# A change to a kernel

A Trainium2 kernel in raw Bass. Each change is traced through the code before it is run; then its result is given, and at the end why.

## The inputs

From the reference program:

~~~python
kernel_name = 'mk_flamingo_gated_d2_seqx_r8_927d6c'
~~~

The reference program's inputs, by name, type and shape:

~~~text
x: float32 [2, 512, 128]
ctx_1024: float32 [2, 154, 128]
g_xattn: float32 [2]
g_ffn: float32 [2]
L0_xattn_Wq: float32 [128, 1024]
L0_xattn_Wk: float32 [128, 1024]
L0_xattn_Wv: float32 [128, 1024]
L0_xattn_Wo: float32 [1024, 128]
L0_xattn_bo: float32 [128]
L0_xattn_q_gamma: float32 [64]
L0_xattn_q_beta: float32 [64]
L0_xattn_k_gamma: float32 [64]
L0_xattn_k_beta: float32 [64]
L0_ffn_w_router: float32 [8, 128]
L0_ffn_w_gate: float32 [256, 128]
L0_ffn_w_down: float32 [8, 128, 256]
L1_xattn_fm_w: float32 [8, 8]
L1_xattn_fm_b: float32 [8]
L1_xattn_fc_w: float32 [128, 256]
L1_xattn_fc_b: float32 [128]
L1_ffn_Wr: float32 [128, 8]
L1_ffn_br: float32 [8]
L1_ffn_W1: float32 [8, 128, 512]
L1_ffn_b1: float32 [8, 512]
L1_ffn_W2: float32 [8, 512, 128]
L1_ffn_b2: float32 [8, 128]
~~~

## The kernel

This version passes the check below. Parts that the changes do not touch are left out, as marked.

~~~python
from contextlib import ExitStack
import numpy as np
import concourse.bass as bass
from concourse import mybir
ALU = mybir.AluOpType
ACT = mybir.ActivationFunctionType
AX = mybir.AxisListType
F32 = mybir.dt.float32
F16 = mybir.dt.float16
BF16 = mybir.dt.bfloat16
U32 = mybir.dt.uint32
P = 128
B, N, D = 2, 512, 128
M = 154
KA, KC, KCP = 128, 26, 32
KW = KA + KCP
TB = N // P
T = B * TB
NH, HD = 16, 64
G = 4
NG = NH // G
GT = B * NG
EPS = 1e-5
# ... lines 24 to 26 left out
FD = 16
R1 = 32
NB = (N * B + E1 * (P - 1)) // P
WS = 64.0
ROWW = 2 * D + 1
ROW = {}
# ... lines 33 to 37 left out
ROWS = _at
def build(nc, x_d, out_d, rows_d, ident_d, tri_d, ctx_d, wq_d, wk_d, wv_d, wo_d, cols_d, fmq_d, unused_d,
          wgate_d, wdown_d, wrouter_d, fcw_d, wr_d, w1_d, b1_d, w2_d, b2_d):
    with ExitStack() as ctx:
        def sb(name, shape, dt=F32):
            return ctx.enter_context(nc.sbuf_tensor(name, shape, dt))
        def sem(name):
            return ctx.enter_context(nc.semaphore(name))
        pay = sb("pay", [P, T, ROWW])
        x = pay[:, :, D:2 * D]
        rows = sb("rows", [P, ROWS])
# ... lines 49 to 64 left out
        def row(name):
            a, b = ROW[name]
            return rows[:, a:b]
# ... lines 68 to 137 left out
        u2 = spare[:, 1024:1536].rearrange("p (i r) -> p i r", r=R1)
        kc = spare[:, 1536:2560].rearrange("p (i n) -> p i n", i=GT)
        rs1 = sb("rs1", [P, N // R1])
        w1f = stage[:, 0:2048].rearrange("p (z v n) -> p z v n", z=2, v=2)
        w1s = big[:, 0:E1 * 2048].rearrange("p (e v n) -> p e v n", e=E1, v=2)
        kT_flat = kT[:].rearrange("p w b h k -> p (w b h k)")
        xs_rows = work[:, 0:NB * ROWW].rearrange("p (b d) -> p b d", b=NB)
        ys_rows = work[:, NB * ROWW:NB * (ROWW + D)].rearrange("p (b d) -> p b d", b=NB)
        xsT = kT_flat[:, 0:2 * NB * P].rearrange("p (v n) -> p v n", v=2)
        hT = kT_flat[:, 2 * NB * P:2 * NB * P + 4 * 2 * F1].rearrange("p (z v n) -> p z v n", z=4, v=2)
        h32 = stage[:, 1024:3072].rearrange("p (z n) -> p z n", z=4)
        ids_i = sb("ids_i", [P, NB], U32)
        oh8 = sb("oh8", [E1, NB], F16)
        b2hl = sb("b2hl", [E1, 2, D], F16)
        e8 = sb("e8", [P, 6, 8])
        e88 = sb("e88", [P, 8, 8])
        slots = sb("slots", [P, T])
        slots_i = sb("slots_i", [P, T], U32)
        bexp = sb("bexp", [P, 2, NB])
        bexp_i = sb("bexp_i", [1, NB], U32)
        boh = sb("boh", [P, NB, E1])
        b1w = e_flat[:, 2 * T * D:2 * T * D + NB * HC1 * E1].rearrange("p (b c e) -> p b c e", b=NB, c=HC1)
        b1s = sb("b1s", [P, NB, HC1])
        xs_d = nc.dram_tensor("sorted_tokens", (NB * P, ROWW), F32, kind="Internal").ap()
        ps = ctx.enter_context(nc.psum_tensor("ps", [P, 8, 512], F32))
        dma = {n: sem("ld_" + n) for n in ("x", "rows", "ident", "tri", "ctx", "wq", "wk", "wv",
                                           "wo", "small", "wdown", "wgate", "fcw", "fmq", "ctx2")}
        dma_e = [sem(f"ld_expert{r}") for r in range(2)]
        s_wg = sem("ffn0_weights_split")
        s_xf = sem("ln_f32")
        s_rt = sem("router_logits")
        s_gm = sem("gate_shifted")
        s_ge = sem("gate_exps")
        s_mk = sem("masks")
        s_cum = sem("mask_cumulated")
        s_hp = sem("hidden0_in_psum")
        s_hs = sem("hidden0_silu")
        s_h0 = sem("hidden0_hi")
        s_l0 = sem("hidden0_lo")
        s_y0 = sem("experts0_in_psum")
        s_yw = sem("experts0_weighted")
        s_x0 = sem("ffn0_added")
        s_fb = sem("feature_biases")
        s_zv = sem("value_features_in_psum")
        s_zb = sem("value_features_biased")
        s_kz = sem("key_blocks_zeroed")
        s_vz = sem("value_blocks_set")
        s_fv = sem("value_features")
        s_zk = sem("key_features_in_psum")
# ... lines 187 to 239 left out
        s_ly = sem("ln_rsqrt")
        s_xn = sem("ln_out")
        s_xt = sem("ln_transposed")
        s_xhi = sem("ln_hi")
        s_xlo = sem("ln_lo")
        s_proj = sem("projection_in_psum")
        s_sqr = sem("squares")
        s_ss = sem("square_sums")
        s_ry = sem("head_rsqrt")
        s_km = sem("keys_normalised")
        s_km2 = sem("keys_doubled")
        s_vh = sem("values_hi")
        s_vl = sem("values_lo")
        s_kt = sem("keys_transposed")
        s_kf = sem("keys_f32")
        s_kh = sem("keys_hi")
        s_kl = sem("keys_lo")
        s_qn = sem("queries_normalised")
        s_qh = sem("queries_hi")
        s_ql = sem("queries_lo")
        s_ones = sem("constant_columns")
        s_vz0 = sem("value_tables_set")
        s_mz = sem("maxima_table_zeroed")
        s_fin = sem("out_stored")
        s_qt = sem("queries_transposed")
        s_qea = sem("queries_out_act")
        s_qed = sem("queries_out_dve")
        s_s1 = sem("scores_for_max")
        s_mx = sem("maxima")
        s_mt = sem("maxima_transposed")
        s_md = sem("maxima_in_stacks")
        s_s2 = sem("scores")
        s_e = sem("exps")
        s_eh = sem("exps_hi")
        s_el = sem("exps_lo")
        s_pv = sem("weighted_values")
        s_st = sem("sums_transposed")
        s_o0 = sem("heads_normalised")
        s_wo = sem("attention_projected")
        s_mv = sem("ln_statistics")
        s_bo = sem("bias_added")
        s_x = sem("residual_updated")
        JOBS = (("kv", 0), ("kv", 1), ("q", 0), ("q", 1), ("q", 2), ("q", 3), ("kv", 2), ("kv", 3),
                ("q", 4), ("q", 5), ("q", 6), ("q", 7))
        NJ = len(JOBS)
        KTJOB = (3, 4, 5, 6, 9, 10, 11, 12)
        PROJ = []
        for _n in range(NJ):
            kind, i = JOBS[_n]
            PROJ.append(("k" if kind == "kv" else "q", i))
            if _n and JOBS[_n - 1][0] == "kv":
                PROJ.append(("km", JOBS[_n - 1][1]))
            if kind == "kv":
                PROJ.append(("v", i))
        def tail_values(part, b, j):
            lo = R1 * j
            return vcb0[lo:lo + KC, part, NG * b:NG * b + NG, :, lo:lo + R1]
        def tail_of(pv, j):
            return pv.rearrange("p (g j) (a d) -> p g j a d", j=G, a=2)[R1 * j:R1 * j + KC, :, j]
        def job_of(what, i):
            return JOBS.index(("q" if what == "q" else "kv", i))
        def pair(n):
            b = 2 * (n % 3)
            return ps[:, b:b + 2, :]
        def pair_of(what, i):
            return pair(PROJ.index((what, i)))
        q_stack = qs.rearrange("p t h a d -> p t h (a d)")
        def groups():
            return range(-2, GT + 1)
        def where(g, j):
            return G * g + j, g // NG, G * (g % NG) + j
        def q_bank(g, half):
            return 4 if g == 0 and half else 5
        SLOTS = (0, 1, 2, G, 3)
        SL = len(SLOTS)
        def s_bank(n):
            return 2 + n % 2
        def attention_pe(pe):
# ... lines 318 to 365 left out
            def summed(g):
                pe.wait_ge(s_el, SL * (g + 1))
                if g:
                    pe.wait_ge(s_st, g)
                for part, e in enumerate((eh, el)):
                    for j in range(G):
                        pe.matmul(ps[R1 * j:R1 * j + R1, 4, :], ones16[:], e[:, g % 2, j, :], start=(part == 0), stop=False,
                                  tile_position=(0, R1 * j))
                for part, e in enumerate((eh, el)):
                    last = pe.matmul(ps[:, 4, :], onesblk[:], e[:, g % 2, G, :], start=False, stop=(part == 1))
                last.then_inc(s_pv, 1)
            def times_values(g, half):
# ... lines 378 to 380 left out
                for n, (e, v) in enumerate(((eh, 0), (eh, 1), (el, 0))):
                    for j in range(G):
                        h = G * (g % NG) + j
                        pe.matmul(ps[R1 * j:R1 * j + R1, 6 + half, :], va[:, v, b, h, R1 * half:R1 * half + R1],
                                  e[:, g % 2, j, :], start=(n == 0), stop=False, tile_position=(0, R1 * j))
                for n, (e, v) in enumerate(((eh, 0), (eh, 1), (el, 0))):
                    last = pe.matmul(ps[:, 6 + half, :], vcb0[:, v, g, half, :], e[:, g % 2, G, :],
                                     start=False, stop=(n == 2))
                last.then_inc(s_pv, 1)
            def projected(t, out, groups):
                for g in groups:
                    for half in range(2):
                        last = pe.matmul(out, o0[:, g, half, (t % TB) * P:(t % TB + 1) * P],
                                         wo[:, (2 * (g % NG) + half) * P:(2 * (g % NG) + half + 1) * P],
                                         start=(g % NG == 0 and half == 0), stop=(g % NG == NG - 1 and half == 1))
                return last
# ... lines 397 to 440 left out
        def queries_out(eng, g, half):
            o = ps[:, q_bank(g, half), :].bitcast(F16).rearrange("p (u n) -> p u n", u=2)
            dst = qT[:, g % 3, 2 * half:2 * half + 2, :]
            eng.wait_ge(s_qt, 2 * g + half + 1)
            if half == 0:
                eng.activation(dst, o, ACT.Copy).then_inc(s_qea, 1)
            else:
                eng.tensor_copy(dst, o).then_inc(s_qed, 1)
        def maxima_to_stacks(sp, g):
            sp.wait_ge(s_mt, g + 1)
            for q in range(P // R1):
                sp.dma_start(qT[P - 1:P, g % 3, :, :].rearrange("p j (t q n) -> p (j t) q n", t=TB, q=P // R1)[:, :, q, :],
                             mx0T[R1 * q:R1 * q + G, g % 2, :].rearrange("p (t n) -> p t n", n=R1)).then_inc(s_md, 16)
# ... lines 454 to 469 left out
        def attention_pool(pool, beside):
            for g in range(GT):
                for n, slot in enumerate(SLOTS):
                    pool.wait_ge(s_eh, SL * g + n + 1)
                    if g >= 2:
                        pool.wait_ge(s_pv, 3 * (g - 1))
                    pool.tensor_tensor(el[:, g % 2, slot, :], e32[:, slot, :], eh[:, g % 2, slot, :],
                                       ALU.subtract).then_inc(s_el, 1)
                beside(g)
        def attention_dve(dve, link, midway):
            def maxima(g, heads):
                for j in heads:
                    i = G * g + j
                    if j == 0 and g >= 2:
                        dve.wait_ge(s_mt, g - 1)
                    for half in range(2):
                        dve.wait_ge(s_s1, 2 * i + half + 1)
                        dve.tensor_reduce(mx0[:, g % 2, 2 * half:2 * half + 2, j],
                                          ps[:, half, 0:2 * M].rearrange("p (u m) -> p u m", u=2),
                                          AX.X, ALU.max).then_inc(s_mx, 1)
            def maxima_transposed(g):
                dve.wait_ge(s_mx, 2 * G * (g + 1))
                if g >= 2:
                    dve.wait_ge(s_md, 64 * (g - 1))
                dve.transpose(mx0T[:, g % 2, :], mx0[:, g % 2].rearrange("p t r -> p (t r)")).then_inc(s_mt, 1)
# ... lines 495 to 519 left out
        def z_bank(g):
            return 5 if g == 1 else 4
        def features_pe(pe):
            def query_features(g):
                if g == 0:
                    pe.wait_ge(s_xf, 3)
                if g == NG:
                    pe.wait_ge(s_xf, 4)
                if g == 2:
                    pe.wait_ge(s_fq, 1)
                if g >= 3:
                    pe.wait_ge(s_ebc, g - 2)
                pe.matmul(ps[:, z_bank(g), :], fmq[:, g % NG].rearrange("p j r -> p (j r)"),
                          xnT[:, N * (g // NG):N * (g // NG) + N], start=True, stop=True).then_inc(s_zq, 1)
            def scores_for_max(g, t):
                if t == 0:
                    pe.wait_ge(s_fq, g + 1)
                    if g == 0:
                        pe.wait_ge(s_fk, 3 * G)
                for u in range(2):
                    if g or t:
                        pe.wait_ge(s_mxb, 2 * (TB * g + t - 1) + u + 1)
                    lo, hi = 2 * R1 * u, 2 * R1 * u + 2 * R1
                    pe.matmul(ps[:, 6 + u, 0:2 * M], qT1[lo:hi, g, t * P:t * P + P], kb[lo:hi, g, 2 * u:2 * u + 2, 0:M],
                              start=True, stop=True, tile_position=(lo, 0)).then_inc(s_s1b, 1)
            def scores(g):
                pe.wait_ge(s_mdb[g % 2], 64 * (g // 2 + 1))
                for j in range(G):
                    if g:
                        pe.wait_ge(s_eb, G * (g - 1) + j + 1)
                    lo, hi = R1 * j, R1 * j + R1
                    pe.matmul(ps[:, j, :], kb[lo:hi, g, j, 0:KA], qT1[lo:hi, g, :], start=True, stop=True,
                              tile_position=(lo, 0)).then_inc(s_sb, 1)
            def scores_c(g):
                pe.wait_ge(s_kc, 1)
                if g:
                    pe.wait_ge(s_ebc, g)
                if g == GT - 2:
                    pe.wait_ge(s_x, 3)
                pe.matmul(ps[:, 4, :], kc[:, g, :], qT1[:, g, :], start=True, stop=True).then_inc(s_sbc, 1)
            def times_values(g):
                b, h = g // NG, G * (g % NG)
                if g == 0:
                    pe.wait_ge(s_fv, 10)
                    pe.wait_ge(s_vz, 5)
                else:
                    pe.wait_ge(s_ut, g)
                for j in range(G):
                    pe.wait_ge(s_eb, G * g + j + 1)
                    pe.matmul(ps[R1 * j:R1 * j + R1, 5, :], va1[:, b, h + j, :], e1[g % 2][:, j, :], start=True, stop=False,
                              tile_position=(0, R1 * j))
            def times_tail_values(g):
                pe.wait_ge(s_ebc, g + 1)
                pe.matmul(ps[:, 5, :], vcb[:, g // NG, g % NG, :], e1[g % 2][:, G, :], start=False, stop=True)\
                    .then_inc(s_u1, 1)
            def projected(t, out, groups):
                for g in groups:
                    last = pe.matmul(out, o1[:, g, (t % TB) * P:(t % TB + 1) * P], fcw[:, g % NG],
                                     start=(g % NG == 0), stop=(g % NG == NG - 1))
                return last
# ... lines 580 to 614 left out
            for t in range(TB, T):
                projected(t, ps[:, t - TB, 0:D], (GT - 1,)).then_inc(s_wo, 1)
        def maxima_to_rows(sp, g):
            sp.wait_ge(s_mtb, g + 1)
            for q in range(P // R1):
                sp.dma_start(qT1[0:P:R1, g, :].rearrange("p (t q n) -> p t q n", t=TB, q=P // R1)[:, :, q, :],
                             mxT[R1 * q:R1 * q + G, g % 2, :].rearrange("p (t n) -> p t n", t=TB)).then_inc(s_mdb[g % 2], 16)
        def features_act(act, beside):
            def query_features(g):
                act.wait_ge(s_zq, g + 1)
                act.activation(qT1[:, g, :], ps[:, z_bank(g), :], ACT.Exp, bias=fbias[:, 0:1],
                               scale=cols[:, 0:1]).then_inc(s_fq, 1)
# ... lines 627 to 639 left out
        def features_dve(dve, link, midway):
# ... lines 641 to 653 left out
            def weighted(g):
                dve.wait_ge(s_u1, g + 1)
                dve.transpose(u1.rearrange("p i r -> p (i r)"), ps[:, 5, :]).then_inc(s_ut, 1)
                dve.wait_ge(s_ut, g + 1)
                link(dve.reciprocal(rs1[:], u1[:, :, FD]))
                link(dve.tensor_tensor(u2[:, :, 0:FD], u1[:, :, 0:FD], rs1[:].unsqueeze(2).to_broadcast([P, N // R1, FD]),
                                       ALU.mult))
                dve.transpose(o1[:, g, :], u2.rearrange("p i r -> p (i r)")).then_inc(s_o1, 1)
# ... lines 662 to 672 left out
        def ln_pe(pe, k):
            for t in range(T):
                pe.wait_ge(s_xn, T * k + t + 1)
                pe.transpose(ps[:, 6 + t // 4, (t % 4) * P:(t % 4 + 1) * P], pay[:, t, 0:D] if k == 3 else xn[:, t, :],
                             ident[:]).then_inc(s_xt, 1)
        def halves(ap):
            return (ap[:, 0:N], ap[:, N:2 * N])
        def ln_act(act, k):
            for u in range(2):
                act.wait_ge(s_xt, T * k + TB * (u + 1))
                if k:
                    act.activation(halves(xnT)[u], ps[:, 6 + u, :], ACT.Copy).then_inc(s_xf, 1)
                if k < 2:
                    act.activation(halves(xh[:, 0, :])[u], ps[:, 6 + u, :], ACT.Copy).then_inc(s_xhi, 1)
        def ln_dve(dve, k):
            for u in range(2):
                dve.wait_ge(s_xhi, 2 * k + u + 1)
                dve.tensor_tensor(halves(xh[:, 1, :])[u], ps[:, 6 + u, :], halves(xh[:, 0, :])[u],
                                  ALU.subtract).then_inc(s_xlo, 1)
        def router_pe(pe, k):
            pe.wait_ge(dma["small"], 5 * 16)
            for t in range(T):
                if t % TB == 0:
                    pe.wait_ge(s_xf, 4 * k + t // TB + 1)
                last = pe.matmul(ps[:, 5, t * 8:t * 8 + 8], xnT[:, t * P:t * P + P], wrt[:, k, :], start=True, stop=True)
            last.then_inc(s_rt, 1)
        DVE_TILES = (1, 3, 5, 7)
        def x0_count(t):
            return sum(u not in DVE_TILES for u in range(t + 1))
        LG, EX, GA, MA, MB, KM, CO, TM = range(8)
        def wide(ap):
            return ap.unsqueeze(2).to_broadcast([P, T, 8])
        def iota():
            return rows[:, ROW["iota"][0]:ROW["iota"][1]].unsqueeze(1).to_broadcast([P, T, 8])
        def gates_dve(dve, k, link, meanwhile=None):
            dve.wait_ge(s_rt, k + 1)
            lp = ps[:, 5, 0:T * 8].rearrange("p (t e) -> p t e", t=T)
            if k:
                br = rows[:, ROW["br"][0]:ROW["br"][1]].unsqueeze(1).to_broadcast([P, T, 8])
                link(dve.tensor_tensor(gt[:, LG], lp, br, ALU.add))
                lp = gt[:, LG]
# ... lines 714 to 724 left out
            for t in range(T):
                last = dve.max_index(gi[:, t, :], g8[:, 0, t, :], gt[:, GA, t, :])
            link(last)
            link(dve.tensor_copy(g8[:, 1], gi[:]))
            link(dve.tensor_tensor(gt[:, MA], iota(), wide(g8[:, 1, :, 0]), ALU.is_equal))
            if k == 0:
                link(dve.tensor_tensor(gt[:, MB], iota(), wide(g8[:, 1, :, 1]), ALU.is_equal))
                link(dve.tensor_tensor(gt[:, MA], gt[:, MA], gt[:, MB], ALU.add))
            dve.tensor_copy(maskb[:], gt[:, MA]).then_inc(s_mk, 1)
        def gates_act(act, k):
            act.wait_ge(s_gm, k + 1)
            act.activation(gt[:, EX], gt[:, LG], ACT.Exp).then_inc(s_ge, 1)
        block = ctx.enter_context(nc.Block())
        @block.sync
        def _(sp):
            for name, dst, src in (
                ("wk", wk, wk_d), ("rows", rows[:], rows_d.partition_broadcast(P)), ("ctx", ctxT, ctx_d),
                ("ident", ident[:], ident_d), ("x", x[:], x_d.rearrange("(t p) d -> p t d", p=P)), ("wv", wv, wv_d), ("wq", wq, wq_d),
                ("tri", tri, tri_d),
                ("wo", wo, wo_d),
            ):
                sp.dma_start(dst, src).then_inc(dma[name], 16)
            for dst, src in ((cols[:], cols_d), (wrt[:, 0, :], wrouter_d), (wrt[:, 1, :], wr_d), (b1c[:], b1_d), (b2s[:], b2_d)):
                sp.dma_start(dst, src).then_inc(dma["small"], 16)
            sp.dma_start(xs_d.rearrange("(b p) d -> p b d", p=P), unused_d.unsqueeze(1).to_broadcast([P, NB, ROWW]))\
              .then_inc(s_zs, 16)
            sp.wait_ge(s_clo, 2)
            sp.wait_ge(s_wlo, 3)
            sp.dma_start(wdf, wdown_d.rearrange("p c n -> p (c n)")).then_inc(dma["wdown"], 16)
            sp.dma_start(wgf, wgate_d).then_inc(dma["wgate"], 16)
            sp.dma_start(fmq, fmq_d).then_inc(dma["fmq"], 16)
            sp.dma_start(fcw, fcw_d).then_inc(dma["fcw"], 16)
            sp.wait_ge(s_proj, 2 * (PROJ.index(("km", 2 * B - 1)) + 1))
            sp.dma_start(ctx2, ctx_d.rearrange("p c k -> p (c k)")).then_inc(dma["ctx2"], 16)
            for g in range(GT):
                maxima_to_stacks(sp, g)
            sp.wait_ge(s_wg, 2)
            for e in range(E1):
                if e >= 2:
                    for g in range(3) if e == 2 else (e,):
                        maxima_to_rows(sp, g)
                    sp.wait_ge(s_wl, 2 * (e - 1))
                sp.dma_start(w1f[:, e % 2, 0, :], w1_d[e]).then_inc(dma_e[e % 2], 16)
                sp.dma_start(w1f[:, e % 2, 1, :].rearrange("p (c d) -> p c d", c=HC1), w2_d[e]).then_inc(dma_e[e % 2], 16)
            sp.wait_ge(s_sc, 16 * T)
            for q in range(4):
                b0, b1 = 4 * q, min(4 * q + 4, NB)
                sp.dma_start(xs_rows[:, b0:b1, 0:D], xs_d[b0 * P:b1 * P, 0:D].rearrange("(b p) d -> p b d", p=P))\
                  .then_inc(s_xl[q], 16)
            for q in range(4):
                b0, b1 = 4 * q, min(4 * q + 4, NB)
                sp.dma_start(xs_rows[:, b0:b1, D:ROWW], xs_d[b0 * P:b1 * P, D:ROWW].rearrange("(b p) d -> p b d", p=P))\
                  .then_inc(s_xr[q], 16)
            sp.wait_ge(s_fin, 16 * NB)
        def heads(ap):
            return ap.rearrange("p (h d) -> p h d", d=HD)
        def bc(ap, shape, axis):
            return ap.unsqueeze(axis).to_broadcast(shape)
        @block.vector
        def _(dve):
            links = [0]
            reciprocals = [0]
            def link(ins, to=None):
                if to is not None:
                    reciprocals[0] += 1
                    ins.then_inc(to, 1)
                    dve.wait_ge(to, reciprocals[0])
                    return
                links[0] += 1
                ins.then_inc(s_dve, 1)
                dve.wait_ge(s_dve, links[0])
            def rsqrt_newton(y, v, t):
                link(dve.tensor_tensor(t, y, y, ALU.mult))
                link(dve.scalar_tensor_tensor(out=t, in0=t, scalar=-0.5, in1=v, op0=ALU.mult, op1=ALU.mult))
                return dve.scalar_tensor_tensor(out=y, in0=t, scalar=1.5, in1=y, op0=ALU.add, op1=ALU.mult)
            def residual(k, u):
                dve.wait_ge(s_wo, T * k + TB * (u + 1))
                dve.wait_ge(s_bo, 2 * k + 2)
                xs = x[:, TB * u:TB * u + TB, :]
                added = ps[:, 0:TB, 0:D] if u else ps[:, 5 - k, :].rearrange("p (t d) -> p t d", t=TB)
                dve.scalar_tensor_tensor(out=xs, in0=added,
                                         scalar=th[:, k:k + 1], in1=xs, op0=ALU.mult, op1=ALU.add).then_inc(s_x, 1)
                dve.wait_ge(s_x, 2 * k + u + 1)
                statistics_of(range(TB * u, TB * u + TB))
            def statistics_of(tiles, by_tile=False):
                for t in tiles:
                    if by_tile and t not in DVE_TILES:
                        dve.wait_ge(s_x0, x0_count(t))
                    i = dve.bn_stats(st[:, t, :], x[:, t, :])
                link(i)
                for t in tiles:
                    i = dve.bn_aggr(mv[:, t, :], st[:, t, :])
                if tiles[-1] == T - 1:
                    i.then_inc(s_mv, 1)
            def layernorm(k):
                dve.wait_ge(s_mv, k + 1)
                dve.tensor_scalar(lnv[:, 0, :], mv[:, :, 1], 1.0, EPS, ALU.mult, ALU.add).then_inc(s_lv, 1)
                dve.wait_ge(s_ly, k + 1)
                link(rsqrt_newton(lnv[:, 1, :], lnv[:, 0, :], lnv[:, 2, :]))
                for t in range(T):
                    dve.tensor_scalar(pay[:, t, 0:D] if k == 3 else xn[:, t, :], x[:, t, :], mv[:, t, 0:1], lnv[:, 1, t:t + 1],
                                      ALU.subtract, ALU.mult).then_inc(s_xn, 1)
            def minus_means(w, i):
                link(dve.tensor_reduce(hmean[:, i, :], heads(w), AX.X, ALU.add, negate=True))
                return dve.tensor_scalar(hmean[:, i, :], hmean[:, i, :], 1.0 / HD, None, ALU.mult)
            def split_lo(w, k):
                dve.tensor_tensor(wsp[:, k, 1, :], w, wsp[:, k, 0, :], ALU.subtract).then_inc(s_wlo, 1)
# ... lines 832 to 837 left out
            L = HD - 1
# ... lines 839 to 841 left out
            link(dve.scalar_tensor_tensor(out=tmp, in0=row("bk"), scalar=s, in1=row("bq"), op0=ALU.mult, op1=ALU.mult))
            link(dve.tensor_scalar(beta[:, 0:L], beta[:, 0:L], beta[:, L:HD], None, ALU.subtract))
            link(dve.tensor_reduce(beta[:, L:HD], tmp, AX.X, ALU.add))
            dve.tensor_copy(beta2[:, 0:L], beta[:, 0:L])
# ... lines 846 to 861 left out
            def counted(ins):
                links[0] += 1
                ins.then_inc(s_dve, 1)
                return links[0]
            def statistics(n):
                now, behind = n < NJ, 0 <= n - 1 < NJ
                if now:
                    kind, i = JOBS[n]
                    dst = ssk[:, 0, i, :] if kind == "kv" else ssq[:, 0, i, :]
                if behind:
                    kind, i = JOBS[n - 1]
                    v, y, t = ((ssk if kind == "kv" else ssq)[:, slot, i, :] for slot in range(3))
                def summed(half):
                    dve.wait_ge(s_sqr, 2 * n + half + 1)
                    hs = slice(half * NH // 2, (half + 1) * NH // 2)
                    return dve.tensor_reduce(dst[:, hs], heads(sq[:, n % 2, :])[:, hs, :], AX.X, ALU.add)
# ... lines 878 to 894 left out
            def normalised(n):
                kind, i = JOBS[n]
                if kind == "kv":
                    if i == 2:
                        dve.wait_ge(s_kt, NG)
# ... lines 900 to 940 left out
            def hidden_lo(c):
                dve.wait_ge(s_h0, c + 1)
                dve.tensor_tensor(hh0[:, c, 1, :], hs[:, c, :], hh0[:, c, 0, :], ALU.subtract).then_inc(s_l0, 1)
# ... lines 944 to 984 left out
            NBL, FIRST, BASE, END = range(4)
            def w8(ap, axis):
                return ap.unsqueeze(axis).to_broadcast([P, 8, 8])
            link(dve.tensor_tensor(e88[:], w8(total, 2), w8(row("k128"), 1), ALU.is_gt))
            link(dve.tensor_reduce(e8[:, NBL], e88[:], AX.X, ALU.add))
            link(dve.tensor_tensor(e88[:], w8(e8[:, NBL], 1), row("before").rearrange("p (a b) -> p a b", a=8), ALU.mult))
            link(dve.tensor_reduce(e8[:, FIRST], e88[:], AX.X, ALU.add))
            dve.tensor_tensor(e8[:, END], e8[:, FIRST], e8[:, NBL], ALU.add)
            link(dve.tensor_scalar(e8[:, BASE], e8[:, FIRST], float(P), -1.0, ALU.mult, ALU.add))
            link(dve.tensor_tensor(gt[:, TM], cum, e8[:, BASE].unsqueeze(1).to_broadcast([P, T, 8]), ALU.add))
            link(dve.tensor_tensor(gt[:, TM], gt[:, TM], gt[:, MA], ALU.mult))
            link(dve.tensor_reduce(slots[:], gt[:, TM], AX.X, ALU.add))
            dve.tensor_copy(slots_i[:], slots[:]).then_inc(s_sl, 1)
            link(dve.tensor_tensor(boh[:], row("block").unsqueeze(2).to_broadcast([P, NB, E1]),
                                   e8[:, END].unsqueeze(1).to_broadcast([P, NB, E1]), ALU.is_ge))
            link(dve.tensor_reduce(bexp[:, 0], boh[:], AX.X, ALU.add))
            link(dve.tensor_scalar(bexp[:, 1], bexp[:, 0], float(E1 - 1), None, ALU.min))
            dve.tensor_copy(bexp_i[:], bexp[0:1, 1]).then_inc(s_be, 1)
            dve.tensor_scalar(oh8[:], bexp[0:E1, 1], cols[0:E1, 4:5], None, ALU.is_equal).then_inc(s_oh, 1)
            link(dve.tensor_tensor(boh[:], row("iota").unsqueeze(1).to_broadcast([P, NB, E1]),
                                   bexp[:, 1].unsqueeze(2).to_broadcast([P, NB, E1]), ALU.is_equal))
            dve.wait_ge(dma["small"], 5 * 16)
            for c in range(HC1):
                last = dve.tensor_tensor(b1w[:, :, c, :], boh[:], b1c[:, :, c].unsqueeze(1).to_broadcast([P, NB, E1]), ALU.mult)
            link(last)
            dve.tensor_reduce(b1s[:].rearrange("p b c -> p (b c)"), b1w.rearrange("p b c e -> p (b c) e"),
                              AX.X, ALU.add).then_inc(s_b1, 1)
            def tokens_lo(q):
                b0, b1 = 4 * q, min(4 * q + 4, NB)
                dve.wait_ge(s_bh, q + 1)
                dve.tensor_tensor(xsT[:, 1, b0 * P:b1 * P], ps[:, 6 + q % 2, 0:(b1 - b0) * P], xsT[:, 0, b0 * P:b1 * P],
                                  ALU.subtract).then_inc(s_bl, 1)
            for q in range(3):
                tokens_lo(q)
            for b in range(NB + 2):
# ... lines 1020 to 1027 left out
                if b >= 2:
                    dve.wait_ge(s_y1, b - 1)
                    if (b - 2) % 4 == 0:
                        q = (b - 2) // 4
                        dve.wait_ge(s_xr[q], 16)
                        dve.tensor_copy(ids_i[:, b - 2:min(b + 2, NB)], xs_rows[:, b - 2:min(b + 2, NB), 2 * D]).then_inc(s_ii, 1)
                    y = ps[:, 2 + b % 2, 0:2 * D].rearrange("p (v n) -> p v n", v=2)
                    link(dve.scalar_tensor_tensor(out=ys_rows[:, b - 2, :], in0=y[:, 0], scalar=th[:, 3:4],
                                                  in1=xs_rows[:, b - 2, D:2 * D], op0=ALU.mult, op1=ALU.add))
                    dve.scalar_tensor_tensor(out=ys_rows[:, b - 2, :], in0=y[:, 1], scalar=th[:, 3:4],
                                             in1=ys_rows[:, b - 2, :], op0=ALU.mult, op1=ALU.add).then_inc(s_ye, 1)
        @block.gpsimd
        def _(pool):
# ... lines 1041 to 1043 left out
            def cast(dst, src):
                return pool.tensor_scalar(dst, src, 1.0, 0.0, ALU.mult, ALU.add)
# ... lines 1046 to 1055 left out
            pool.tensor_tensor(heads(wkm)[:, :, 0:HD - 1], heads(wkm)[:, :, 0:HD - 1],
                               heads(wkm)[:, :, HD - 1:HD].to_broadcast([P, NH, HD - 1]),
                               ALU.subtract).then_inc(s_wkm, 1)
            pool.wait_ge(dma["tri"], 16)
# ... lines 1060 to 1098 left out
            def beside0(g):
                if g == 3:
                    pool.wait_ge(s_tanh, 1)
                    pool.wait_ge(s_xn, T)
                    pool.tensor_scalar(obo[:, 0, :], row("bo"), th[:, 0:1], 0.0, ALU.mult, ALU.add).then_inc(s_bo, 1)
                    pool.wait_ge(s_bo, 1)
                    pool.tensor_tensor(x[:], x[:], obo[:, 0, :].unsqueeze(1).to_broadcast([P, T, D]),
                                       ALU.add).then_inc(s_bo, 1)
            attention_pool(pool, beside0)
            links = [0]
            def link(ins):
                links[0] += 1
                ins.then_inc(s_pool, 1)
                pool.wait_ge(s_pool, links[0])
# ... lines 1113 to 1136 left out
                    link(pool.tensor_tensor(yw[:, t % 2, 0:half, :], yw[:, t % 2, 0:half, :],
                                            yw[:, t % 2, half:2 * half, :], ALU.add))
                pool.tensor_tensor(x[:, t, :], x[:, t, :], yw[:, t % 2, 0, :], ALU.add).then_inc(s_x0, 1)
            pool.wait_ge(s_xn, 2 * T + T)
            pool.tensor_scalar(obo[:, 1, :], row("fcb"), th[:, 1:2], 0.0, ALU.mult, ALU.add).then_inc(s_bo, 1)
            pool.wait_ge(s_bo, 3)
            pool.tensor_tensor(x[:], x[:], obo[:, 1, :].unsqueeze(1).to_broadcast([P, T, D]), ALU.add).then_inc(s_bo, 1)
            def weights_lo(e):
                pool.wait_ge(s_wh, e + 1)
                for v in range(2):
                    pool.tensor_tensor(w1s[:, e, 1, 512 * v:512 * v + 512], w1f[:, e % 2, v, :],
                                       w1s[:, e, 0, 512 * v:512 * v + 512], ALU.subtract).then_inc(s_wl, 1)
            for e in range(E1):
                weights_lo(e)
            pool.wait_ge(s_sl, 1)
            pool.wait_ge(s_zs, 16)
            pool.wait_ge(s_id, 1)
            for t in range(T):
                pool.indirect_dma_start(out=xs_d, out_offset=bass.IndirectOffsetOnAxis(ap=slots_i[:, t:t + 1], axis=0),
                                        in_=pay[:, t, :], in_offset=None).then_inc(s_sc, 16)
            def scattered(b):
                pool.wait_ge(s_ye, b + 1)
                if b % 4 == 0:
                    pool.wait_ge(s_ii, b // 4 + 1)
                pool.indirect_dma_start(out=out_d, out_offset=bass.IndirectOffsetOnAxis(
                    ap=ids_i[:, b:b + 1], axis=0), in_=ys_rows[:, b, :], in_offset=None, bounds_check=B * N - 1, oob_is_err=False)\
                    .then_inc(s_fin, 16)
            for b in range(NB + 3):
                if b < NB:
                    pool.wait_ge(s_h1, HC1 * (b + 1))
                    if b >= 4:
                        pool.wait_ge(s_y1, b - 3)
                    cast(hT[:, b % 4, 0, :], h32[:, b % 4, :]).then_inc(s_h1h, 1)
                if b >= 3:
                    scattered(b - 3)
        @block.scalar
        def _(act):
            links = [0]
            def link(ins):
                links[0] += 1
                ins.then_inc(s_act, 1)
                act.wait_ge(s_act, links[0])
            def rsqrt_first(y, v):
                link(act.activation(y, v, ACT.Ln))
                return act.activation(y, y, ACT.Exp, scale=-0.5)
            act.preload_act_table(ACT.Tanh)
            act.wait_ge(dma["rows"], 16)
            act.activation(th[:], rows[:, ROW["gx"][0]:ROW["gf"][1]], ACT.Tanh).then_inc(s_tanh, 1)
            act.preload_act_table_set("natural_log_exp_and_others")
            act.wait_ge(dma["ctx"], 16)
            act.activation(c16[:, 0, :], ctxT.rearrange("p a b -> p (a b)"), ACT.Copy).then_inc(s_chi, 1)
# ... lines 1188 to 1193 left out
            for n in range(NJ + 2):
                if n < NJ:
                    kind, i = JOBS[n]
                    what = "k" if kind == "kv" else "q"
                    if n >= 2:
                        act.wait_ge(s_ss, n - 1)
# ... lines 1200 to 1203 left out
                if 0 <= n - 1 < NJ:
                    kind, i = JOBS[n - 1]
                    act.wait_ge(s_ss, n)
                    st_ = ssk if kind == "kv" else ssq
                    rsqrt_first(st_[:, 1, i, :], st_[:, 0, i, :]).then_inc(s_ry, 1)
                if n < NJ and JOBS[n][0] == "kv":
# ... lines 1210 to 1242 left out
            def layernorm(k):
                act.wait_ge(s_lv, k + 1)
                rsqrt_first(lnv[:, 1, :], lnv[:, 0, :]).then_inc(s_ly, 1)
                ln_act(act, k)
# ... lines 1247 to 1258 left out
            def key_features(r):
                i0, i1 = 3 * r, min(3 * r + 3, GT)
                act.wait_ge(s_zk, r + 1)
                for j in range(G):
                    lo, hi = R1 * j, R1 * j + R1
                    act.activation(kb[lo:hi, i0:i1, j, 0:M],
                                   ps[lo:hi, 6 + r % 2, 0:(i1 - i0) * M].rearrange("p (i m) -> p i m", m=M), ACT.Exp,
                                   bias=fbias[lo:hi, 1:2], scale=cols[lo:hi, 0:1]).then_inc(s_fk, 1)
# ... lines 1267 to 1280 left out
            def weights_hi(e):
                act.wait_ge(dma_e[e % 2], 32 * (e // 2 + 1))
                act.activation(w1s[:, e, 0, :], w1f[:, e % 2].rearrange("p v n -> p (v n)"), ACT.Copy).then_inc(s_wh, 1)
# ... lines 1284 to 1287 left out
            def tokens_hi(q):
                b0, b1 = 4 * q, min(4 * q + 4, NB)
                act.wait_ge(s_bt, q + 1)
                act.activation(xsT[:, 0, b0 * P:b1 * P], ps[:, 6 + q % 2, 0:(b1 - b0) * P], ACT.Copy).then_inc(s_bh, 1)
# ... lines 1292 to 1304 left out
        def _(pe):
# ... lines 1306 to 1308 left out
            def project(n, xs, k):
                for half in range(2):
                    banks_free(n - 3, half)
                    for i, (a, w) in enumerate(((0, 0), (0, 1), (1, 0))):
                        last = pe.matmul(pair(n)[:, half, :], xs[a], wsp[:, k, w, half * 512:half * 512 + 512],
                                         start=(i == 0), stop=(i == 2))
                    last.then_inc(s_proj, 1)
# ... lines 1316 to 1329 left out
            def banks_free(n, half):
                if n < 0:
                    return
                what, i = PROJ[n]
                if what == "k":
                    pe.wait_ge(s_sqr, 2 * job_of(what, i) + half + 1)
                elif what == "km":
                    pe.wait_ge(s_km, 2 * i + half + 1)
                elif what == "v":
                    pe.wait_ge(s_vl, i + 1)
                else:
                    pe.wait_ge(s_qn, 2 * i + half + 1)
# ... lines 1342 to 1371 left out
            HILO = ((0, 0), (0, 1), (1, 0))
# ... lines 1373 to 1397 left out
            def key_features(r):
                if r == 2:
                    pe.wait_ge(s_fk, G)
                for n, i in enumerate(range(3 * r, min(3 * r + 3, GT))):
                    last = pe.matmul(ps[:, 6 + r % 2, n * M:n * M + M], fmq[:, i % NG].rearrange("p j r -> p (j r)"),
                                     ctx2[:, 2 * P * (i // NG):2 * P * (i // NG) + M], start=True, stop=True)
                last.then_inc(s_zk, 1)
# ... lines 1405 to 1438 left out
            def block_in(q):
                pe.wait_ge(s_xl[q], 16)
                if q >= 2:
                    pe.wait_ge(s_bl, q - 1)
                for b in range(4 * q, min(4 * q + 4, NB)):
                    last = pe.transpose(ps[:, 6 + q % 2, (b % 4) * P:(b % 4 + 1) * P], xs_rows[:, b, 0:D], ident[:])
                last.then_inc(s_bt, 1)
            def block_hidden(b):
                if b >= 2:
                    pe.wait_ge(s_h1, HC1 * (b - 1))
                for c in range(HC1):
                    for i, (v, a) in enumerate(HILO):
                        w = w1s[:, bass.ds(expert[b], 1), v, c * P:(c + 1) * P].rearrange("p a n -> p (a n)")
                        last = pe.matmul(ps[:, b % 2, c * P:(c + 1) * P], w, xsT[:, a, b * P:(b + 1) * P],
                                         start=(i == 0), stop=(i == 2))
                last.then_inc(s_h1p, 1)
            def block_output(b):
# ... lines 1456 to 1458 left out
                y = ps[:, 2 + b % 2, 0:2 * D].rearrange("p (v n) -> p v n", v=2)
                pe.matmul(ps[:, 2 + b % 2, 0:2 * D], oh8[:, b:b + 1].to_broadcast([E1, P]),
                          b2hl[:].rearrange("e v n -> e (v n)"), start=True, stop=False)
                for c in range(HC1):
                    w = w1s[:, bass.ds(expert[b], 1), :, 512 + c * P:512 + (c + 1) * P].rearrange("p a v n -> p (a v) n")
                    for a in ((0, 1) if c == 0 else (1, 0)):
                        last = pe.matmul(y[:, 0:2 - a, :], hT[:, b % 4, a, c * P:(c + 1) * P], w[:, 0:2 - a, :],
                                         start=False, stop=(c == HC1 - 1 and a == 0))
                last.then_inc(s_y1, 1)
            pe.wait_ge(s_wl, 2 * E1)
# ... lines 1469 to 1481 left out
NAMES = ("rows", "ident", "tri", "ctx", "wq", "wk", "wv", "wo", "cols", "fmq", "unused", "wgate", "wdown", "wrouter",
         "fcw", "wr", "w1", "b1", "w2", "b2")
def laid_out(i):
    f = {k: np.asarray(v) for k, v in i.items()}
    row = np.zeros((1, ROWS), np.float32)
    for name, v in (("bo", f["L0_xattn_bo"]), ("gq", f["L0_xattn_q_gamma"]), ("bq", f["L0_xattn_q_beta"]),
                    ("gk", f["L0_xattn_k_gamma"]), ("bk", f["L0_xattn_k_beta"]), ("gx", f["g_xattn"]),
                    ("gf", f["g_ffn"]), ("fmb", np.tile(f["L1_xattn_fm_b"], NH)), ("fcb", f["L1_xattn_fc_b"]),
                    ("br", f["L1_ffn_br"]), ("iota", np.arange(8)), ("k128", P * np.arange(8)),
                    ("before", np.tril(np.ones((8, 8)), -1).reshape(-1)), ("block", np.arange(NB))):
        row[0, ROW[name][0]:ROW[name][1]] = v
    c = f["ctx_1024"]
    tiles = []
    for b in range(B):
        tiles.append(c[b, :KA])
        tiles += [np.concatenate([c[b, KA:M], c[b, :KCP - KC]])] * G
    fmq = np.zeros((NH, 8, NG, G, R1), np.float32)
    for h in range(NH):
        for at in (FD, FD + 8):
            fmq[h, :, h // G, h % G, at:at + 8] = f["L1_xattn_fm_w"].T
    fcw = np.zeros((G, R1, NG, D), np.float32)
    fcw[:, 0:FD] = f["L1_xattn_fc_w"].T.reshape(NG, G, FD, D).transpose(1, 2, 0, 3)
    cols = np.zeros((G, R1, 6 + T), np.float32)
    cols[0, 0:E1, 4] = np.arange(E1)
    cols[:, :, 6:] = np.arange(B * N).reshape(T, G, R1).transpose(1, 2, 0)
    unused = np.zeros((P, ROWW), np.float32)
    unused[:, 2 * D] = B * N + np.arange(P)
    cols[:, FD:FD + 8, 0], cols[:, FD + 8:R1, 0] = 1.0, -1.0
    cols[:, FD:R1, 1] = np.tile(f["L1_xattn_fm_b"], 2)
    cols[:, 0:FD, 2] = cols[:, 1:FD, 3] = -200.0
    return {
        "x": f["x"].reshape(B * N, D), "rows": row, "ident": np.eye(P, dtype=np.float32),
        "tri": np.triu(np.ones((P, P), np.float32)),
        "ctx": np.concatenate(tiles).T.reshape(D, 2 * B, P),
        "wq": f["L0_xattn_Wq"], "wk": f["L0_xattn_Wk"], "wv": f["L0_xattn_Wv"], "wo": f["L0_xattn_Wo"].reshape(NG, G, 2, R1, D).transpose(1, 3, 0, 2, 4).reshape(P, NG * 2 * D),
        "cols": cols.reshape(P, 6 + T), "unused": unused, "fmq": fmq.reshape(P, NG, G, R1), "wgate": f["L0_ffn_w_gate"].T,
        "wdown": f["L0_ffn_w_down"].transpose(2, 0, 1).reshape(2, P, E0 * D).transpose(1, 0, 2),
        "wrouter": f["L0_ffn_w_router"].T, "fcw": fcw.reshape(P, NG, D),
        "wr": f["L1_ffn_Wr"], "w1": f["L1_ffn_W1"], "b1": f["L1_ffn_b1"].reshape(E1, HC1, P).transpose(2, 0, 1),
        "w2": f["L1_ffn_W2"].reshape(E1, HC1, P, D).transpose(0, 2, 1, 3), "b2": f["L1_ffn_b2"],
    }
def kernel(**inputs):
    from concourse import bacc
    from concourse.bass_utils import run_bass_kernel_spmd
    nc = bacc.Bacc("TRN2", target_bir_lowering=False, num_devices=1)
    arrays = {k: np.ascontiguousarray(v) for k, v in laid_out(inputs).items()}
    aps = {k: nc.dram_tensor(k + "_in", v.shape, mybir.dt.from_np(v.dtype), kind="ExternalInput").ap()
           for k, v in arrays.items()}
    out = nc.dram_tensor("out", (B * N, D), F32, kind="ExternalOutput").ap()
    build(nc, aps["x"], out, *[aps[k] for k in NAMES])
    r = run_bass_kernel_spmd(nc, [{k + "_in": v for k, v in arrays.items()}], core_ids=[0])
    return r.results[0]["out"].reshape(B, N, D)
~~~

## The check

Each version is built for the chip and then run in the instruction-level simulator with its race detector on. The run must end, and the outputs must be finite and agree with the reference within bounds. A version can fail by a data race, a semaphore race, a deadlock, NaN or inf, wrong values, a read of memory that it has not written, or a refusal by the build. The simulator fills memory that was never written with NaN and refuses most reads of bytes that still belong to an earlier tile.

## Change 1, to the kernel above

~~~diff
--- before.py
+++ after.py
@@ -159,6 +159,7 @@
         b1w = e_flat[:, 2 * T * D:2 * T * D + NB * HC1 * E1].rearrange("p (b c e) -> p b c e", b=NB, c=HC1)
         b1s = sb("b1s", [P, NB, HC1])
         xs_d = nc.dram_tensor("sorted_tokens", (NB * P, ROWW), F32, kind="Internal").ap()
+        ys_d = nc.dram_tensor("outputs", (B * N + NB * P, D), F32, kind="Internal").ap()
         ps = ctx.enter_context(nc.psum_tensor("ps", [P, 8, 512], F32))
         dma = {n: sem("ld_" + n) for n in ("x", "rows", "ident", "tri", "ctx", "wq", "wk", "wv",
                                            "wo", "small", "wdown", "wgate", "fcw", "fmq", "ctx2")}
@@ -261,6 +262,7 @@
         s_vz0 = sem("value_tables_set")
         s_mz = sem("maxima_table_zeroed")
         s_fin = sem("out_stored")
+        s_ys = sem("outputs_stored")
         s_qt = sem("queries_transposed")
         s_qea = sem("queries_out_act")
         s_qed = sem("queries_out_dve")
@@ -746,7 +748,7 @@
                 sp.dma_start(dst, src).then_inc(dma[name], 16)
             for dst, src in ((cols[:], cols_d), (wrt[:, 0, :], wrouter_d), (wrt[:, 1, :], wr_d), (b1c[:], b1_d), (b2s[:], b2_d)):
                 sp.dma_start(dst, src).then_inc(dma["small"], 16)
-            sp.dma_start(xs_d.rearrange("(b p) d -> p b d", p=P), unused_d.unsqueeze(1).to_broadcast([P, NB, ROWW]))\
+            sp.dma_start(xs_d.rearrange("(b p) d -> p b d", p=P), unused_d.rearrange("(b p) d -> p b d", p=P))\
               .then_inc(s_zs, 16)
             sp.wait_ge(s_clo, 2)
             sp.wait_ge(s_wlo, 3)
@@ -775,7 +777,9 @@
                 b0, b1 = 4 * q, min(4 * q + 4, NB)
                 sp.dma_start(xs_rows[:, b0:b1, D:ROWW], xs_d[b0 * P:b1 * P, D:ROWW].rearrange("(b p) d -> p b d", p=P))\
                   .then_inc(s_xr[q], 16)
-            sp.wait_ge(s_fin, 16 * NB)
+            sp.wait_ge(s_ys, 16 * NB)
+            sp.dma_start(out_d, ys_d[0:B * N]).then_inc(s_fin, 16)
+            sp.wait_ge(s_fin, 16)
         def heads(ap):
             return ap.rearrange("p (h d) -> p h d", d=HD)
         def bc(ap, shape, axis):
@@ -1158,9 +1162,9 @@
                 pool.wait_ge(s_ye, b + 1)
                 if b % 4 == 0:
                     pool.wait_ge(s_ii, b // 4 + 1)
-                pool.indirect_dma_start(out=out_d, out_offset=bass.IndirectOffsetOnAxis(
-                    ap=ids_i[:, b:b + 1], axis=0), in_=ys_rows[:, b, :], in_offset=None, bounds_check=B * N - 1, oob_is_err=False)\
-                    .then_inc(s_fin, 16)
+                pool.indirect_dma_start(out=ys_d, out_offset=bass.IndirectOffsetOnAxis(
+                    ap=ids_i[:, b:b + 1], axis=0), in_=ys_rows[:, b, :], in_offset=None)\
+                    .then_inc(s_ys, 16)
             for b in range(NB + 3):
                 if b < NB:
                     pool.wait_ge(s_h1, HC1 * (b + 1))
@@ -1504,8 +1508,8 @@
     cols = np.zeros((G, R1, 6 + T), np.float32)
     cols[0, 0:E1, 4] = np.arange(E1)
     cols[:, :, 6:] = np.arange(B * N).reshape(T, G, R1).transpose(1, 2, 0)
-    unused = np.zeros((P, ROWW), np.float32)
-    unused[:, 2 * D] = B * N + np.arange(P)
+    unused = np.zeros((NB * P, ROWW), np.float32)
+    unused[:, 2 * D] = B * N + np.arange(NB * P)
     cols[:, FD:FD + 8, 0], cols[:, FD + 8:R1, 0] = 1.0, -1.0
     cols[:, FD:R1, 1] = np.tile(f["L1_xattn_fm_b"], 2)
     cols[:, 0:FD, 2] = cols[:, 1:FD, 3] = -200.0
~~~

### Trace

1. Hunks in order.
 - New DRAM tensor `ys_d`, name "outputs", `(B * N + NB * P, D)` F32, Internal.
 - New semaphore `s_ys`.
 - The fill of `xs_d` on the sync queue now reads `unused_d.rearrange("(b p) d -> p b d", p=P)` instead of a broadcast of P rows; it increments `s_zs` as before.
 - The end of the sync stream: wait `s_ys` for 16 * NB, copy `ys_d[0:B * N]` to `out_d` on `s_fin`, wait `s_fin` for 16.
 - `scattered(b)` writes `ys_d` instead of `out_d`, drops `bounds_check`/`oob_is_err`, and increments `s_ys`.
 - Host: `unused` grows from P to NB * P rows, with column 2 * D holding B * N + arange(NB * P).

2. Numbers. B * N = 1024 and T = 8. E1's definition is left out, but `e8`, `e88` and the [8, 8] tables carry 8 expert columns and `gt` masks span 8, so E1 = 8 fits. NB = (1024 + 8 * 127) // 128 = 2040 // 128 = 15. The loops over `q` in range(4) with `min(4 * q + 4, NB)` give 4, 4, 4, 3 blocks, which agrees. NB * P = 1920; `ys_d` has 2944 rows of 128.

3. The fill. Destination `xs_d` is (1920, 257) and its view is [128, 15, 257]. The source is now (1920, 257), since `kernel` declares the input with `v.shape`, and its view is also [128, 15, 257]. Row b * 128 + p goes to row b * 128 + p. Is the descriptor count safe? 1920 rows on 16 engines give 120 runs of 1028 bytes each, far under the 65,535 limit that the Trainium skill states. Both sides are DRAM of one dtype, so the sync queue may issue it. The pool still has `pool.wait_ge(s_zs, 16)` before its first `xs_d` scatter, and one DMA is all that the printed lines put on `s_zs`. The order of fill before scatter stands.

4. Are the ids right? Row r of the fill carries 1024 + r, for r in 0..1919, so 1024..2943, all exact in fp32. Each token scatter writes whole rows `pay[:, t, :]` of 257 columns, whose last column carries the token id; its writer is in left-out lines and signals `s_id`, which the pool awaits. A used slot therefore holds an id below 1024, an unused slot its own 1024 + r. Every slot ends with a distinct id, provided that slots are distinct: with k = 1 only `MA` of one expert is set per token (`if k == 0` adds the second), and `slots` is the cumulated rank plus a per-expert block base, so they are.

5. Do the ids stay in bounds without `bounds_check`? The largest is 2943 and `ys_d` has rows 0..2943. Block trips: b = 0 uses slots 0..127, ids below 1024 or in 1024..1151; b = 7 uses slots 896..1023, ids at most 2047; b = 14 uses 1792..1919, ids at most 2943. `ids_i` is U32 and filled by `dve.tensor_copy(ids_i[:, b - 2:min(b + 2, NB)], xs_rows[..., 2 * D])` after `s_xr[q]`, which covers columns D..256 and so the id column. At loop b = 2 it fills columns 0..3, at b = 6 columns 4..7, at b = 14 columns 12..14. `scattered(b)` waits `s_ii` for b // 4 + 1 at every b with b % 4 == 0: 1 at b = 0, 4 at b = 12. The later blocks of a group follow that wait on the same engine. In bounds.

6. The scatter form. `out=ys_d` whole, `out_offset` on axis 0 from a [128, 1] U32 column, `in_=ys_rows[:, b, :]` of [128, 128], with no `bounds_check`. The token scatter to `xs_d` has the same argument form, full-width rows included. It stays on gpsimd, where the Trainium skill puts indirect DMA. It also warns that repeated indices within one DMA keep only one writer; step 4 gives distinct indices. Across the DMAs, 15 may be in flight together without order: could two write the same row? Ids are distinct over all 1920 slots, so the rows are disjoint. Formerly the unused ids repeated in every block but were dropped by the bounds check; now they land, and the host's longer arange is what keeps them apart.

7. Do the now-stored unused rows carry bad values? Their `xs` columns are zeros from the fill, so hidden and output values come from biases and weights and are finite; their residual columns are zero too. These rows were computed before the change as well, only not stored. They land at 1024 and above, which nobody reads.

8. Is everything that the last copy reads written? It reads rows 0..1023 of `ys_d`. Each of the 1024 tokens sits in one slot, each slot in one block, and with 15 blocks all slots are processed: the worst case is floor(2040 / 128) = 15 blocks. So each row is written exactly once, as whole 128-column rows from `ys_rows`. No unwritten row is read.

9. Order of that copy. `s_ys` is incremented only by `scattered(b)`, once for each b in 0..14: the loop runs b from 0 to 17 and calls `scattered(b - 3)` for 3..17. The total is 15 * 16 = 240 and the wait is `16 * NB` = 240. The Trainium skill says that several DMAs sharing a semaphore can fill an intermediate count together; here the wait is for the full total, which no subset can meet. Every scatter has therefore landed before sync issues the copy. Shapes are [1024, 128] on both sides, F32, DRAM to DRAM; no cast, so the hardware-generated queue may carry it.

10. `s_fin` now receives one 16 from that copy, and the wait is 16. No other printed line uses it. Could a stale count meet it? The old increments in `scattered` are removed, so no.

11. Deadlock. The final sync wait depends on the pool's scatters, which need `s_ye` (vector) and `s_ii`. Sync has by then issued all `s_xl` and `s_xr` loads, so nothing in that chain awaits a later sync instruction. The copy is last in its stream.

12. Buffers and names. `ys_d` lives in DRAM, about 1.5 MB, so SBUF is untouched. "outputs" differs from "out" and "sorted_tokens". One more semaphore: the printed declarations run to roughly 150, with some left out, against the 256 on the core, of which some are reserved; a refusal is unlikely. The left-out part of `block_output` and others are not touched by the diff.

13. Was a wait lost? The removed `sp.wait_ge(s_fin, 16 * NB)` kept the run open until the scatters ended; the `s_ys` wait does that now, and `s_fin` at 16 covers the copy into `out_d`. `out_d` has that copy as its only printed writer.

14. Weighing. No fault is found. The riskiest new access is the read of `ys_d[0:B * N]`, closed by `sp.wait_ge(s_ys, 16 * NB)` for order and by the one-slot-per-token placement for coverage; the scatter without `bounds_check` is closed by `unused[:, 2 * D] = B * N + np.arange(NB * P)` against 2944 rows. The small remaining doubt is the semaphore count and the race detector's view of overlapping scatters, for which the ids are disjoint. The forecast is that the version passes.

Verdict before the run: it passes the check (chance of passing: 92 in 100).

### Result

The version passed the check. It also gave the right result on a Trainium2 chip.

## Why change 1 passed

A near version failed with a data race:

~~~text
RaceCondition: Single-core race (core 0)
WRITE(outputs) without proper synchronization with prior op WRITE(outputs) that updates outputs_stored to 16, but this WRITE only waited on outputs_stored >= 0. Both are SDMA packets (numbered per (queue, engine) ring, over the whole run, in the order their producers registered them): prior is packet #8 on SWDGE queue 0 (qPoolDynamic) engine 4; current is packet #16 on SWDGE queue 0 (qPoolDynamic) engine 4: same ring (engine 4), but no packet from #8 up to (not including) #16 carries DMB or WB, and a bit on the later packet itself orders nothing before it. Remedy: DMB or WB on the earlier pack [cut]
[cut]
~~~

From that version to this one:

~~~diff
--- before.py
+++ after.py
@@ -160,5 +160,5 @@
         b1s = sb("b1s", [P, NB, HC1])
         xs_d = nc.dram_tensor("sorted_tokens", (NB * P, ROWW), F32, kind="Internal").ap()
-        ys_d = nc.dram_tensor("outputs", (B * N + P, D), F32, kind="Internal").ap()
+        ys_d = nc.dram_tensor("outputs", (B * N + NB * P, D), F32, kind="Internal").ap()
         ps = ctx.enter_context(nc.psum_tensor("ps", [P, 8, 512], F32))
         dma = {n: sem("ld_" + n) for n in ("x", "rows", "ident", "tri", "ctx", "wq", "wk", "wv",
@@ -749,5 +749,5 @@
             for dst, src in ((cols[:], cols_d), (wrt[:, 0, :], wrouter_d), (wrt[:, 1, :], wr_d), (b1c[:], b1_d), (b2s[:], b2_d)):
                 sp.dma_start(dst, src).then_inc(dma["small"], 16)
-            sp.dma_start(xs_d.rearrange("(b p) d -> p b d", p=P), unused_d.unsqueeze(1).to_broadcast([P, NB, ROWW]))\
+            sp.dma_start(xs_d.rearrange("(b p) d -> p b d", p=P), unused_d.rearrange("(b p) d -> p b d", p=P))\
               .then_inc(s_zs, 16)
             sp.wait_ge(s_clo, 2)
@@ -1509,6 +1509,6 @@
     cols[0, 0:E1, 4] = np.arange(E1)
     cols[:, :, 6:] = np.arange(B * N).reshape(T, G, R1).transpose(1, 2, 0)
-    unused = np.zeros((P, ROWW), np.float32)
-    unused[:, 2 * D] = B * N + np.arange(P)
+    unused = np.zeros((NB * P, ROWW), np.float32)
+    unused[:, 2 * D] = B * N + np.arange(NB * P)
     cols[:, FD:FD + 8, 0], cols[:, FD + 8:R1, 0] = 1.0, -1.0
     cols[:, FD:R1, 1] = np.tile(f["L1_xattn_fm_b"], 2)
~~~

The easiest place to break is the scatter, which now has no `bounds_check`. Rows of unused slots used to be dropped; now they are stored, and no wait orders one `scattered(b)` DMA behind another. Disjoint destinations are what keep them safe. `unused[:, 2 * D] = B * N + np.arange(NB * P)` and the unbroadcast fill give each of the 1920 slots its own id, 1024 to 2943, inside the 2944 rows of `ys_d`. Token ids stay below 1024, one slot each.

The near version shows the opposite. With `np.arange(P)` and `to_broadcast([P, NB, ROWW])`, position p of every block carried id 1024 + p, so two blocks with an unused position p wrote one row of "outputs". The message names two WRITEs of `outputs` on engine 4's ring, the earlier one bringing `outputs_stored` to 16 (the first scatter); it does not say which scatter the later one is. The rule comes from the message and the Trainium skill: one ring does not order writes.

The final copy is safe because `sp.wait_ge(s_ys, 16 * NB)` asks for all 240 increments.

The trace in hindsight. The forecast was right. Step 6 decided it: it asked whether two scatters could write one row and named the longer arange as what separates them, which is the near version's fault. Steps 8 and 9 closed the final read: 15 scatters, 240 increments, the full total. One step is false: step 12, "the printed declarations run to roughly 150"; the printed ones come to 81, 17 for loads and 64 others, `s_ys` included, with more in left-out lines. The build accepted them, which settles that doubt. Step 2's E1 = 8 was inferred, since its definition is left out, and steps 4 and 8 rest on left-out lines for `cum` and for the id column. The result also settles the doubt over overlapping scatters.

To carry over. When a scatter loses the bounds check that dropped padding rows, check that the padding ids are distinct across all scatters in flight, not only within one, and that the destination has a row for the largest id.
